# A change to a kernel

A Trainium2 kernel in raw Bass. Each change is traced through the code before it is run; then its result is given, and at the end why.

## The inputs

The reference program's inputs, by name, type and shape:

~~~text
L0_attn_hidden_states: float32 [4, 512, 512]
L0_attn_q_weight: float32 [512, 512]
L0_attn_q_scale: float32 [512]
L0_attn_k_weight: float32 [128, 512]
L0_attn_k_scale: float32 [128]
L0_attn_v_weight: float32 [128, 512]
L0_attn_v_scale: float32 [128]
L0_attn_o_weight: float32 [512, 512]
L0_attn_o_scale: float32 [512]
L0_ffn_w1: float32 [1792, 512]
L0_ffn_mean_w1: float32 [1792, 512]
L0_ffn_w2: float32 [512, 1792]
L0_ffn_mean_w2: float32 [512, 1792]
L0_ffn_w3: float32 [1792, 512]
L0_ffn_mean_w3: float32 [1792, 512]
~~~

## The kernel

This version passes the check below. Parts that the changes do not touch are left out, as marked.

~~~python
import numpy as np
import concourse.bass as bass
from concourse import mybir
from contextlib import ExitStack
FP32 = mybir.dt.float32
FP32R = mybir.dt.float32r
BF16 = mybir.dt.bfloat16
I32 = mybir.dt.int32
I8 = mybir.dt.int8
ALU = mybir.AluOpType
ACT = mybir.ActivationFunctionType
AX = mybir.AxisListType
P = 128
BATCH, SEQ, HID = 4, 512, 512
HEADS, KV_HEADS = 32, 8
HEAD_DIM = HID // HEADS
REP = HEADS // KV_HEADS
GROUPS = BATCH * KV_HEADS
INTER = 1792
KT = HID // P
TT = SEQ // P
NT = BATCH * TT
IT = INTER // P
QT, KTILE, VTILE, OT = 0, 4, 5, 6
WTILES = 10
# ... lines 26 to 29 left out
SHIFT_MAX = 3e38
ROWS = 3 * HEAD_DIM
SHIFTED = ROWS + 2
HALF = 64
J_ORDER = (0, 2, 1, 3)
# ... lines 35 to 47 stand in the diff
Q_RING = 3
V_SLOTS = 3
def positive(eng, sem, value):
    if not isinstance(value, int) or value > 0:
        eng.wait_ge(sem, value)
def settle(eng):
    eng.nop(nofuse=True)
Y_RING = 2
RING = 4
class Chain:
    def __init__(self, eng, sem):
        self.eng, self.sem, self.base, self.k, self.saved = eng, sem, 0, 0, 0
# ... lines 60 to 69 left out
def decoder_layer(nc, x, q_w, q_s, k_w, k_s, v_w, v_s, o_w, o_s, w1, m1, w2, m2, w3, m3, out):
    ctx = ExitStack()
    def sem(name):
        return ctx.enter_context(nc.semaphore(name))
    def sems(name, n):
        return [sem(f"{name}{i}") for i in range(n)]
    def region(scope):
# ... lines 77 to 83 stand in the diff
    keep = region(ctx)
    ident = keep("ident", [P, P])
    ident16 = keep("ident16", [P, P], BF16)
# ... lines 87 to 89 left out
    fac_row = keep("fac_row", [P, 2, KT, P])
# ... lines 91 to 95 left out
    stage = [mid(f"stage{p}", [P, 3, HID]) for p in range(RING)]
    wn, mn = stage[0::2], stage[1::2]
# ... lines 98 to 100 left out
    q_slot = [mid(f"q_slot{s}", [P, 2, SEQ], FP32R) for s in range(4)]
    k_slot = [mid(f"k_slot{s}", [P, SEQ], FP32R) for s in range(4)]
# ... lines 103 to 112 left out
    with ExitStack() as scope:
        sb = region(scope)
        xn = sb("xn", [P, TT, HID])
        signs = sb("signs_qkv", [P, KT, BIT_IN], FP32R)
        scl = sb("scl", [P, WTILES])
        wstat = sb("wstat", [P, 6, WTILES])
# ... lines 119 to 124 left out
        q_hi = [sb(f"q_hi{s}", [P, SEQ], FP32R) for s in range(Q_RING)]
        q_lo = [sb(f"q_lo{s}", [P, SEQ], FP32R) for s in range(Q_RING)]
        g_mask = [sb(f"g_mask{p}", [P, SEQ], I32) for p in range(2)]
        g_alt = [sb(f"g_alt{p}", [P, SEQ]) for p in range(2)]
# ... lines 129 to 139 left out
    an = late("an", [P, TT, HID])
    ah = late("ah", [P, KT, SEQ], FP32R)
    al = late("al", [P, KT, SEQ], FP32R)
    x1 = late("x1", [P, TT, HID])
# ... lines 144 to 160 left out
    psum = ctx.enter_context(nc.psum_tensor("psum", [P, 8, 512], FP32))
    BANK = [psum[:, i, :] for i in range(8)]
    x_in = sems("x_in", BATCH)
# ... lines 164 to 166 left out
    wstat_ok = sem("wstat_ok")
    oscale_ok = sem("oscale_ok")
# ... lines 169 to 176 stand in the diff
    dve_ch = sem("dve_ch")
    xn_ok = sem("xn_ok")
    xT_ok = sem("xT_ok")
# ... lines 180 to 185 left out
    yq_ok = sem("yq_ok")
    mask_ok = sem("mask_ok")
    yg_ok = sem("yg_ok")
    qh_ok = sem("qh_ok")
    ql_ok = sem("ql_ok")
    part_out = sems("part_out", Q_RING)
    vT_mm = sem("vT_mm")
# ... lines 193 to 198 stand in the diff
    mT_ok = sem("mT_ok")
    sh_hi = sem("sh_hi")
# ... lines 201 to 207 left out
    fw_in = sems("fw_in", 2)
    fd_ok = sem("fd_ok")
    fabs_ok = sem("fabs_ok")
    fsgn_ok = sem("fsgn_ok")
    facc_ok = sem("facc_ok")
    sums_in = sem("sums_in")
    rec_out = sem("rec_out")
    an_in = sem("an_in")
    x_again = sem("x_again")
# ... lines 217 to 234 left out
    m_in = sems("m_in", RING)
# ... lines 236 to 250 left out
    res_ok = sem("res_ok")
    out_done = sem("out_done")
# ... lines 253 to 258 stand in the diff
    GATE, UP, DOWN = 0, 1, 2
    NORM_STEP = KT + TT
    LAG = 4
    MT = KTILE + 2
# ... lines 263 to 269 stand in the diff
        return (6, 7, 6, 7)[n] if isinstance(b, int) else (6, 7, GATE, UP)[n]
# ... lines 271 to 278 stand in the diff
                          q_dram[g, 2 * h:2 * h + 2].rearrange("j r t -> r j t")).then_inc(done, 16)
            eng.dma_start(k_slot[s][HALF * h:HALF * h + ROWS].bitcast(FP32), k_dram[g]).then_inc(done, 16)
    def beside(g, kt):
        b, at = g // KV_HEADS + 1, 4 * (g % KV_HEADS) + kt
        if b == BATCH:
            return ("project", PROJECT_AT.index(at)) if at in PROJECT_AT else None
        if XT_AT <= at < XT_AT + KT:
# ... lines 286 to 294 left out
        for kt in range(TT):
# ... lines 296 to 306 left out
    def ring_free(eng, user):
# ... lines 308 to 311 left out
        if kind == "max":
            eng.wait_ge(sh_lo, which[0] + 1)
        elif kind == "score":
            eng.wait_ge(exp_ok, score_number(*which) + 1)
        elif kind == "xT":
            eng.wait_ge(xe_ok, 4 * (which[0] - 1) + which[1] + 1)
        elif kind == "item" and which[2] == 0:
            eng.wait_ge(y0_ok, NI * (which[0] - 1) + which[1] + 1)
        elif kind == "item":
            eng.wait_ge(yq_ok, NI * which[0] + which[1] + 1)
        elif kind == "project":
            eng.wait_ge(oy_ok, which[0] + 1)
        else:
# ... lines 325 to 332 stand in the diff
            hi, lo = q_hi[c % Q_RING][:].bitcast(FP32), q_lo[c % Q_RING][:].bitcast(FP32)
            g = KV_HEADS * b + 2 * m
            def place(r):
                if i == 0:
                    return k_dram[KV_HEADS * b:KV_HEADS * (b + 1), r:r + HEAD_DIM, :]
                return q_dram[g:g + 2, :, r:r + HEAD_DIM, :].rearrange("g j d t -> (g j) d t")
            sp.wait_ge(qh_ok, c + 1)
            sp.dma_start(place((0, HEAD_DIM)[i == 0]), hi).then_inc(part_out[c % Q_RING], 16)
            sp.dma_start(place((HEAD_DIM, 2 * HEAD_DIM)[i == 0]), hi).then_inc(part_out[c % Q_RING], 16)
            sp.wait_ge(ql_ok, c + 1)
            sp.dma_start(place((2 * HEAD_DIM, 0)[i == 0]), lo).then_inc(part_out[c % Q_RING], 16)
        def group_stored(g):
# ... lines 345 to 371 stand in the diff
                sp.wait_ge(ready, g + 1)
                sp.dma_start(q_slot[s][r:P:HALF].bitcast(FP32).rearrange("h j (t c) -> h (j t) c", c=P),
                             shift[s % 2][:, part, :].bitcast(FP32)).then_inc(shift_in[s], 16)
        def store_values(g, s):
            sp.wait_ge(u_ok, g + 1)
            sp.dma_start(u_dram.rearrange("b k r c t -> (b k r c) t")[bass.ds(P * g, P)], u_sb[s % 2][:]
# ... lines 378 to 383 left out
        def load_tile(e, dst, sources, done):
            for k in range(2):
                sp.dma_start(dst[:, k, :], sources[k][bass.ds(e * P, P), :]).then_inc(done, 16)
            sp.dma_start(dst[:, 2, :].rearrange("p (t c) -> p t c", c=P),
                         sources[2][:, bass.ds(e * P, P)].rearrange("(t p) c -> p t c", p=P)).then_inc(done, 16)
        def load_sums(b):
            settle(sp)
            for k in range(KT):
# ... lines 392 to 418 stand in the diff
            if g < LAST_G:
                load_shift(g + 1, (s + 1) % 4)
            if g + 3 < GROUPS:
                positive(sp, t_mm, 16 * g)
                group_stored(g + 3)
                load_group(sp, g + 3, (s + 3) % 4, slot_in[(s + 3) % 4])
            if g > 0:
# ... lines 426 to 461 stand in the diff
        def store_residual(b):
            sp.wait_ge(x1_ok, 4 * (b + 1))
            settle(sp)
            sp.dma_start(x1_dram[bass.ds(4 * b, 4)].rearrange("t p c -> p t c"), x1[:]).then_inc(x1_out, 16)
        for e in range(RING, IT):
            sp.wait_ge(wT_mm, 3 * (e - RING + 1))
            load_tile(e, stage[e % RING], (m1, m3, m2), m_in[e % RING])
        store_residual(0)
        for p in range(2):
            sp.wait_ge(u_out[p], 16 * GROUPS // 2)
# ... lines 472 to 501 left out
    def _(pool):
# ... lines 503 to 517 left out
        for s in range(4):
            for h in range(2):
                nc.gpsimd.memset(k_slot[s][HALF * h + 32:HALF * h + HALF].bitcast(FP32), 1.0).then_inc(slot_init, 1)
        pool.wait_ge(slot_init, 8)
        for s in range(V_SLOTS):
            nc.gpsimd.memset(v_slot[s][:, :, HEAD_DIM:], 1.0).then_inc(slot_init, 1)
        nc.gpsimd.memset(dacc[:], 0.0).then_inc(facc_init, 1)
        def fill_values(g):
            nc.gpsimd.tensor_copy(v_slot[g % V_SLOTS][:, :, 0:HEAD_DIM], v_sb[:, g, :, :]).then_inc(vs_ok, 1)
        def norm_tokens(b, t):
# ... lines 528 to 530 left out
                pool.wait_ge(rstd_ok, b + 1)
            nc.gpsimd.tensor_scalar(xn[:, t, :], xn[:, t, :], mv[:, n, 0:1], rstd[:, n:n + 1],
# ... lines 533 to 538 stand in the diff
        for t in range(TT):
            norm_tokens(1, t)
        def split_tokens(b, kt):
            pool.wait_ge(xe_ok, 4 * (b - 1) + kt + 1)
            if kt == 0:
                pool.wait_ge(q_mm, NI * b)
            raw = xn[:, :, kt * P:(kt + 1) * P]
            hi, lo = [part[:, kt, :].rearrange("p (t c) -> p t c", c=P) for part in (xh, xl)]
            nc.gpsimd.tensor_copy(hi, raw).then_inc(xh_ok, 1)
            pool.wait_ge(xh_ok, 4 * b + kt + 1)
            nc.gpsimd.tensor_tensor(lo, raw, hi.bitcast(FP32), ALU.subtract).then_inc(xl_ok, 1)
        def guard_item(b, i):
            n, m = NI * b + i, ITEMS[i]
            y, alt, mask = yq[n % 2][:], g_alt[n % 2][:], g_mask[n % 2][:]
            pool.wait_ge(yq_ok, n + 1)
            if i == 1:
                pool.wait_ge(vT_mm, b)
            else:
                pool.wait_ge(ql_ok, 5 * b + (i - 1 if i else 0))
            nc.gpsimd.tensor_scalar(alt, y, GUARD, -GUARD, ALU.min, ALU.max).then_inc(mask_ok, 1)
            nc.gpsimd.tensor_scalar(mask, y, wstat[:, 4, m:m + 1], 0.0, ALU.mult, ALU.is_equal).then_inc(mask_ok, 1)
        def split_item(b, i):
            c, n = 5 * b + i, NI * b + i
            pool.wait_ge(yg_ok, n + 1)
            if c >= Q_RING:
                pool.wait_ge(part_out[c % Q_RING], STORES * (c // Q_RING))
            nc.gpsimd.tensor_copy(q_hi[c % Q_RING][:], g_alt[n % 2][:]).then_inc(qh_ok, 1)
            pool.wait_ge(qh_ok, c + 1)
            nc.gpsimd.tensor_tensor(q_lo[c % Q_RING][:], g_alt[n % 2][:], q_hi[c % Q_RING][:].bitcast(FP32), ALU.subtract
                                    ).then_inc(ql_ok, 1)
        def difference(e, k):
            if k == 0:
                pool.wait_ge(fw_in[e % 2], 96 * (e // 2 + 1))
            nc.gpsimd.tensor_tensor(wn[e % 2][:, k, :], wn[e % 2][:, k, :], mn[e % 2][:, k, :], ALU.subtract).then_inc(fd_ok, 1)
        def add_magnitude(e, k):
            pool.wait_ge(fabs_ok, 3 * e + k + 1)
            positive(pool, facc_ok, 3 * e + k - 2)
            nc.gpsimd.tensor_tensor(dacc[:, k, :], dacc[:, k, :], mn[e % 2][:, k, :], ALU.add).then_inc(facc_ok, 1)
        def pool_slice(g, kt):
            b, at = g // KV_HEADS, 4 * (g % KV_HEADS) + kt
            if kt == 3 and g + 2 < GROUPS:
                positive(pool, pv_mm, 4 * g)
                if (g + 2) % KV_HEADS == 0:
                    pool.wait_ge(v_ok, (g + 2) // KV_HEADS + 1)
                fill_values(g + 2)
            if b + 2 < BATCH and at in NORM_AT:
                norm_tokens(b + 2, NORM_AT.index(at))
            if b + 1 < BATCH:
                if SPLIT_AT <= at < SPLIT_AT + KT:
                    split_tokens(b + 1, at - SPLIT_AT)
                for i in range(NI):
                    if at == ITEM_AT[i] + GUARD_LAG:
                        guard_item(b + 1, i)
                    if at == ITEM_AT[i] + PRED_LAG and i < 5:
                        split_item(b + 1, i)
            for e in range(IT):
                if 0 <= 4 * g + kt - DIFF_AT[e] < 3:
                    difference(e, 4 * g + kt - DIFF_AT[e])
                if 0 <= 4 * g + kt - DIFF_AT[e] - SUM_LAG < 3:
                    add_magnitude(e, 4 * g + kt - DIFF_AT[e] - SUM_LAG)
        for g in range(GROUPS):
# ... lines 600 to 622 left out
    def _(act):
# ... lines 624 to 629 left out
        for src, t0, tiles in ((q_s, QT, 4), (k_s, KTILE, 1), (v_s, VTILE, 1), (o_s, OT, 4)):
            act.dma_start(scl[:, t0:t0 + tiles], src.rearrange("(t p) -> p t", p=P),
                          allow_slow_non_contiguous=True).then_inc(scl_in, 16)
        def sign_tile(m):
            nc.scalar.activation(w_sgn[:, m, :], w_nat[:, m, :], ACT.Sign, scale=wstat[:, 2, m:m + 1]).then_inc(sgn_ok, 1)
        def signs_out(m):
            n = SIGN_ORDER.index(m)
            act.wait_ge(sgnT_ok, n + 1)
            dst = signs[:, :, m * P:(m + 1) * P] if m < OT else signs_o[:, :, (m - OT) * P:(m - OT + 1) * P]
            src = BANK[SIGN_BANK[n % 2]].bitcast(BF16)[:, 0:HID].rearrange("p (t c) -> p t c", c=P)
            nc.scalar.activation(dst, src, ACT.Copy).then_inc(signs_ok, 1)
        def scale_item(b, i, bank, half=None):
            n = NI * b + i
            c = slice(0, SEQ) if half is None else slice(HSEQ * half, HSEQ * (half + 1))
            if half == 0:
                act.wait_ge(q0_mm, NI * (b - 1) + i + 1)
            else:
                act.wait_ge(q_mm, n + 1)
            positive(act, yg_ok, n + 1 - Y_RING)
            nc.scalar.activation(yq[n % 2][:, c], BANK[bank][:, c], ACT.Copy, scale=wstat[:, 3, ITEMS[i]:ITEMS[i] + 1]
                                 ).then_inc(y0_ok if half == 0 else yq_ok, 1)
        def hi_item(i):
            act.wait_ge(yg_ok, i + 1)
            if i >= Q_RING:
                act.wait_ge(part_out[i % Q_RING], STORES)
            nc.scalar.activation(q_hi[i % Q_RING][:], g_alt[i % 2][:], ACT.Copy).then_inc(qh_ok, 1)
        def values_out(b, bank):
            act.wait_ge(vT_mm, b + 1)
            nc.scalar.activation(v_sb[:, KV_HEADS * b:KV_HEADS * (b + 1), :, :],
                                 BANK[bank].rearrange("p (t h d) -> p h t d", t=TT, d=HEAD_DIM), ACT.Copy).then_inc(v_ok, 1)
        act.wait_ge(wstat_ok, 1)
        for m in (KTILE, VTILE):
            sign_tile(m)
        for m in (KTILE, VTILE):
            signs_out(m)
        for kt in range(KT):
            act.wait_ge(xT_ok, kt + 1)
            nc.scalar.activation(xh[:, kt, :], BANK[kt], ACT.Copy).then_inc(xh_ok, 1)
        act.wait_ge(wstat_ok, 2)
        for m in (QT, QT + 1):
            sign_tile(m)
        signs_out(QT)
        act.wait_ge(oscale_ok, 1)
        scale_item(0, 0, 4)
        signs_out(QT + 1)
        for m in (QT + 2, QT + 3):
            sign_tile(m)
        hi_item(0)
        for m in (QT + 2, QT + 3):
            signs_out(m)
        for i in range(1, NI):
            scale_item(0, i, 4 + i % 2)
            if i > 1:
                hi_item(i - 1)
        values_out(0, VT_BANK)
        act.wait_ge(wstat_ok, 3)
        for m in range(OT, WTILES):
# ... lines 687 to 692 stand in the diff
            if kind == "xT":
                kt = which[0]
                act.wait_ge(xT_ok, 4 * b + kt + 1)
                nc.scalar.activation(xn[:, :, kt * P:(kt + 1) * P], BANK[bank].rearrange("p (t c) -> p t c", c=P),
                                     ACT.Copy).then_inc(xe_ok, 1)
            elif kind == "item":
# ... lines 699 to 701 left out
        def hi_attended(b, kt):
            act.wait_ge(aT_ok, 4 * b + kt + 1)
            positive(act, o_mm, 4 * b)
            nc.scalar.activation(ah[:, kt, :], an[:, kt, :], ACT.Copy).then_inc(ah_ok, 1)
# ... lines 706 to 784 left out
    def _(dve):
        dve.nop(nofuse=True).then_inc(h_ok, CREDIT)
        dve.nop(nofuse=True).then_inc(hl_ok, CREDIT)
        dve.nop(nofuse=True).then_inc(res_ok, CREDIT)
        v = nc.vector
# ... lines 790 to 796 stand in the diff
            for t in range(TT * b, TT * (b + 1)):
                v.bn_aggr(mv[:, t, :], stats[:, t, :]).then_inc(stat_ch, 1)
            dve.wait_ge(stat_ch, 9 * b + 2 * TT)
            c = slice(TT * b, TT * (b + 1))
            v.tensor_scalar(ve[:, c], mv[:, c, 1], EPS, None, ALU.add).then_inc(stat_ch, 1)
        def weight_scales(n):
            t0, tiles = WEIGHT_SETS[n]
            c = slice(t0, t0 + tiles)
            dve.wait_ge(w_in[n], (32, 16, 16)[n])
            chain.link(v.tensor_reduce(wstat[:, 0, c], w_nat[:, c, :], AX.X, ALU.add, apply_absolute_value=True))
            chain.link(v.tensor_scalar(wstat[:, 1, c], wstat[:, 0, c], 1.0 / HID, 1e-8, ALU.mult, ALU.max))
            v.reciprocal(wstat[:, 2, c], wstat[:, 1, c]).then_inc(wstat_ok, 1)
        def output_scales(c):
            chain.link(v.tensor_tensor(wstat[:, 5, c], wstat[:, 1, c], scl[:, c], ALU.mult))
            chain.link(v.tensor_scalar(wstat[:, 0, c], wstat[:, 5, c], 0.0, 0.0, ALU.mult, ALU.is_equal))
            v.tensor_scalar(wstat[:, 4, c], wstat[:, 0, c], -1.0, 1.0, ALU.mult, ALU.add)
            v.tensor_scalar(wstat[:, 3, c], wstat[:, 5, c], -FLT_MAX, FLT_MAX, ALU.max, ALU.min).then_inc(oscale_ok, 1)
# ... lines 814 to 818 left out
        for t in range(TT):
            v.tensor_scalar(xn[:, t, :], xn[:, t, :], mv[:, t, 0:1], rstd[:, t:t + 1], ALU.subtract, ALU.mult).then_inc(xn_ok, 1)
# ... lines 821 to 823 left out
        dve.wait_ge(oscale_ok, 1)
        def select_item(b, i):
            n = NI * b + i
            dve.wait_ge(mask_ok, 2 * n + 2)
            settle(dve)
            v.copy_predicated(g_alt[n % 2][:], g_mask[n % 2][:], yq[n % 2][:]).then_inc(yg_ok, 1)
        def guard(i):
            y, alt, mask, m = yq[i % 2][:], g_alt[i % 2][:], g_mask[i % 2][:], ITEMS[i]
            dve.wait_ge(yq_ok, i + 1)
            if i >= 2:
                dve.wait_ge(ql_ok, i - 1)
            v.tensor_scalar(alt, y, GUARD, -GUARD, ALU.min, ALU.max).then_inc(mask_ok, 1)
            v.tensor_scalar(mask, y, wstat[:, 4, m:m + 1], 0.0, ALU.mult, ALU.is_equal).then_inc(mask_ok, 1)
            if i > 0:
                lo_item(i - 1)
            select_item(0, i)
        def lo_item(i):
            dve.wait_ge(qh_ok, i + 1)
            v.tensor_tensor(q_lo[i % Q_RING][:], g_alt[i % 2][:], q_hi[i % Q_RING][:].bitcast(FP32), ALU.subtract).then_inc(ql_ok, 1)
        for kt in range(KT):
            dve.wait_ge(xh_ok, kt + 1)
            v.tensor_tensor(xl[:, kt, :], BANK[kt], xh[:, kt, :].bitcast(FP32), ALU.subtract).then_inc(xl_ok, 1)
        for i in range(NI):
            guard(i)
        weight_scales(2)
        output_scales(slice(OT, WTILES))
        def maxima(nn):
            g, q, jj = nn // 8, nn % 8 // 2, nn % 2
            dve.wait_ge(s_mm, nn + 1)
            pair = psum[:, 2 * jj:2 * jj + 2, :]
            column = nmx[g % 2][:].rearrange("p (h j t) -> p h j t", h=2, j=2)[:, :, jj, q]
            v.tensor_reduce(column, pair, AX.X, ALU.max, negate=True).then_inc(s_max, 1)
        def split_shift(g):
# ... lines 857 to 859 left out
            src = BANK[ring_bank(("max", g))][0:REP * TT, 0:P]
            v.tensor_scalar(shift[g % 2][:, 0, :], src, -SHIFT_MAX, SHIFT_MAX, ALU.max, ALU.min).then_inc(sh_hi, 1)
            dve.wait_ge(sh_hi, g + 1)
            v.scalar_tensor_tensor(shift[g % 2][:, 1, :], src, -SHIFT_MAX, shift[g % 2][:, 0, :].bitcast(FP32),
                                   ALU.max, ALU.subtract).then_inc(sh_lo, 1)
# ... lines 865 to 867 left out
        def attended(b, kt):
            if kt == 0:
                dve.wait_ge(an_in, 128 * (b + 1))
            v.tensor_tensor(an[:, kt, :], an[:, kt, :], al[:, kt, :].bitcast(FP32), ALU.mult).then_inc(aT_ok, 1)
        def lo_attended(b, kt):
            dve.wait_ge(ah_ok, 4 * b + kt + 1)
            v.tensor_tensor(al[:, kt, :], an[:, kt, :], ah[:, kt, :].bitcast(FP32), ALU.subtract).then_inc(al_ok, 1)
        def lo_norm(b, kt):
            dve.wait_ge(fxh_ok, 4 * b + kt + 1)
            v.tensor_tensor(fxl[:, kt, :], BANK[norm_bank(b, kt)], fxh[:, kt, :].bitcast(FP32), ALU.subtract
                            ).then_inc(fxl_ok, 1)
# ... lines 879 to 885 stand in the diff
        def guard_output(chain):
            y = oy[:]
# ... lines 888 to 890 left out
            chain.link(v.scalar_tensor_tensor(o_mask[:], y, 0.0, row[1], ALU.mult, ALU.is_equal))
        def add_output(b, t, chain):
# ... lines 893 to 899 stand in the diff
        def residual(b, t, chain):
            scale_output(b, t, 6 + t % 2)
            guard_output(chain)
            add_output(b, t, chain)
        def second_norm(b, chain):
            settle(dve)
            for t in range(TT):
                last = v.bn_aggr(mv2[:, t, :], st2[:, t, :])
# ... lines 908 to 922 left out
        def dve_slice(g, kt):
            b, at = g // KV_HEADS, 4 * (g % KV_HEADS) + kt
# ... lines 925 to 944 left out
            if b == BATCH - 1:
                if ATTENDED_AT <= at < ATTENDED_AT + KT:
                    attended(0, at - ATTENDED_AT)
                if ATTENDED_AT + 2 <= at < ATTENDED_AT + 2 + KT:
                    lo_attended(0, at - ATTENDED_AT - 2)
                if at - 2 in PROJECT_AT:
                    guard_output(c_chain)
                if at - 3 in PROJECT_AT:
                    add_output(0, PROJECT_AT.index(at - 3), c_chain)
            if 4 * g + kt == TOTALS_SLICE:
# ... lines 955 to 967 stand in the diff
        second_norm(0, c_chain)
        dve.wait_ge(coeff_ok, 1)
        dve.wait_ge(fsgn_ok, 3 * IT)
        for e in range(IT):
            slot = e % RING
            dve.wait_ge(m_in[slot], 48 * (e // RING + 1))
# ... lines 974 to 1029 left out
    def _(pe):
        pe.nop(nofuse=True).then_inc(d_mm, CREDIT)
        mm, tr = nc.tensor.matmul, nc.tensor.transpose
        pe.wait_ge(const_ok, 5)
        def transpose_signs(m):
            n = SIGN_ORDER.index(m)
            pe.wait_ge(sgn_ok, n + 1)
            positive(pe, signs_ok, n - 1)
            for kt in range(KT):
                last = tr(BANK[SIGN_BANK[n % 2]].bitcast(BF16)[:, kt * P:(kt + 1) * P], w_sgn[:, m, kt * P:(kt + 1) * P], ident16[:])
            last.then_inc(sgnT_ok, 1)
        def transpose_tokens(b, kt, bank):
            for t in range(TT):
                last = tr(BANK[bank][:, t * P:(t + 1) * P], xn[:, t, kt * P:(kt + 1) * P], ident[:])
            last.then_inc(xT_ok, 1)
        def project_item(b, i, bank, half=None):
            m = ITEMS[i]
            w = slice(m * P, (m + 1) * P)
            c = slice(0, SEQ) if half is None else slice(HSEQ * half, HSEQ * (half + 1))
            for kt in range(KT):
                mm(BANK[bank][:, c], signs[:, kt, w], xh[:, kt, c], start=(kt == 0), stop=False)
                last = mm(BANK[bank][:, c], signs[:, kt, w], xl[:, kt, c], start=False, stop=(kt == KT - 1))
            last.then_inc(q0_mm if half == 0 else q_mm, 1)
        def transpose_values_in(b, bank):
            n = NI * (b + 1)
            pe.wait_ge(yg_ok, n)
            for t in range(TT):
                last = tr(BANK[bank][:, t * P:(t + 1) * P], g_alt[(n - 1) % 2][:, t * P:(t + 1) * P], ident[:])
            last.then_inc(vT_mm, 1)
        def first_item(i):
            positive(pe, yq_ok, i - 1)
            project_item(0, i, 4 + i % 2)
        for m in (KTILE, VTILE):
            transpose_signs(m)
        pe.wait_ge(xn_ok, TT)
        for kt in range(KT):
            transpose_tokens(0, kt, kt)
        pe.wait_ge(signs_ok, 1)
        pe.wait_ge(xl_ok, KT)
        first_item(0)
        for m in (QT, QT + 1):
            transpose_signs(m)
        pe.wait_ge(signs_ok, 3)
        first_item(1)
        for m in (QT + 2, QT + 3):
            transpose_signs(m)
        pe.wait_ge(signs_ok, OT)
# ... lines 1077 to 1088 stand in the diff
            if kind == "project":
                project(0, b, ring_bank(user))
                return
            if kind == "xT":
# ... lines 1093 to 1100 left out
                transpose_values_in(b, ring_bank(user))
        def scores(nn):
# ... lines 1103 to 1109 stand in the diff
                last = mm(BANK[2 * jj + h], q_slot[s][rows, jj, q * P:(q + 1) * P], k_slot[s][rows, :], start=True, stop=True)
            last.then_inc(s_mm, 1)
        def transpose_maxima(g):
            pe.wait_ge(s_max, 8 * g + 8)
            ring_free(pe, ("max", g))
            tr(BANK[ring_bank(("max", g))][0:REP * TT, 0:P], nmx[g % 2][:], ident[:]).then_inc(mT_ok, 1)
        def shifted_scores(g, kt, j):
# ... lines 1117 to 1120 left out
            h, jj = divmod(j, 2)
# ... lines 1122 to 1124 left out
        def weigh_values(g, kt):
# ... lines 1126 to 1129 left out
            for j in range(REP):
                last = mm(psum[32 * j:32 * j + 32, 6, :], v_slot[g % V_SLOTS][:, kt, :], probs[kt][:, j, :],
                          start=(kt == 0), stop=(kt == TT - 1))
            last.then_inc(pv_mm, 1)
        def project(b, t, bank):
# ... lines 1135 to 1139 left out
            for kt in range(KT):
                mm(BANK[bank], ah[:, kt, t * P:(t + 1) * P], signs_o[:, kt, :], start=(kt == 0), stop=False)
                last = mm(BANK[bank], al[:, kt, t * P:(t + 1) * P], signs_o[:, kt, :],
                          start=False, stop=(kt == KT - 1))
            last.then_inc(o_mm, 1)
        def transpose_norm(b, kt):
# ... lines 1146 to 1153 left out
            for t in range(TT):
                last = tr(BANK[norm_bank(b, kt)][:, t * P:(t + 1) * P], an[:, t, kt * P:(kt + 1) * P], ident[:])
            last.then_inc(x2T_mm, 1)
        def pe_slice(g, kt):
# ... lines 1158 to 1174 left out
            if 4 * g + kt == MEANS_SLICE:
                pe.wait_ge(dtot_ok, 1)
                pe.wait_ge(s_max, S_USES)
# ... lines 1178 to 1183 stand in the diff
            for kt in range(TT):
                pe_slice(g, kt)
        weigh_values(LAST_G, TT - 1)
        pe.wait_ge(u_ok, GROUPS)
        for e in range(IT):
            for k in range(3):
# ... lines 1190 to 1194 left out
                for t in range(TT):
                    last = tr(BANK[3 * (e % 2) + k][:, t * P:(t + 1) * P], stage[e % RING][:, k, t * P:(t + 1) * P], ident[:])
# ... lines 1197 to 1206 left out
        def gate_up(n, p, start=None):
            for k, (bank, used, done) in enumerate(((GATE, silu_ok, g_mm), (UP, h_ok, u_mm))):
                pe.wait_ge(wl_ok, 2 * n + k + 1)
                pe.wait_ge(used, CREDIT + n)
                for kt in range(KT):
                    c = slice(kt * P, (kt + 1) * P)
                    last = three(BANK[bank], wh[p][:, k, c], wl[p][:, k, c], fxh[:, kt, :], fxl[:, kt, :],
                                 kt == 0, kt == KT - 1)
                last.then_inc(done, 1)
        def down(n, p, first, final):
            pe.wait_ge(dl_ok, n + 1)
            pe.wait_ge(hl_ok, CREDIT + n + 1)
            for t in range(TT):
                c = slice(t * P, (t + 1) * P)
                last = three(BANK[DOWN + t], hh[p][:, c], hl[p][:, c], dh[p][:], dl[p][:], first, final)
# ... lines 1222 to 1268 left out
~~~

## The check

Each version is built for the chip and then run in the instruction-level simulator with its race detector on. The run must end, and the outputs must be finite and agree with the reference within bounds. A version can fail by a data race, a semaphore race, a deadlock, NaN or inf, wrong values, a read of memory that it has not written, or a refusal by the build. The simulator fills memory that was never written with NaN and refuses most reads of bytes that still belong to an earlier tile. The race detector takes semaphore waits and drains, with what follows from them, as order. Queue order serves between TensorE's matmuls and transposes, except in the row-tile case below; on another engine it does not order a compute instruction's write after an earlier compute instruction's read, whatever the distance. It also counts as data races, when nothing orders them, two engines on one PSUM bank and 32-partition quadrant, reads included; two matmuls from different row tiles of one tiling mode into one bank and quadrant; and two Pool instructions in which different Q7 cores both read or both write the same 16 partitions, the cores being counted from each operand's start partition. A wait on an engine's compute instruction covers its earlier compute instructions. Most reads of SBUF or PSUM bytes last written under another tensor's name are refused, padding included.

## Change 1, to the kernel above

~~~diff
--- before.py
+++ after.py
@@ -35,13 +35,14 @@
 RING3 = (4, 5, 7)
 ITEMS = (KTILE, QT, QT + 1, QT + 2, QT + 3, VTILE)
 SLICES = KV_HEADS * TT
-XT_AT, SPLIT_AT, STATS_AT, AGGR_AT = 0, 1, 12, 16
+XT_AT, SPLIT_AT, STATS_AT, AGGR_AT = 0, 1, 14, 18
 NORM_AT = (24, 26, 28, 30)
 ITEM_AT = tuple(5 + 3 * i for i in range(len(ITEMS)))
 GUARD_LAG, PRED_LAG = 2, 4
 VT_AT = 26
-INVERT_AT, ATTENDED_AT = 27, 4
-PROJECT_AT = (11, 16, 20, 26)
+STORE_AT = (8, 12, 16, 20, 24)
+INVERT_AT, ATTENDED_AT = 27, 9
+PROJECT_AT = (15, 19, 23, 27)
 HSEQ = SEQ // 2
 DIFF_AT = tuple(range(5, 112, 8))
 SIGN_LAG, ABS_LAG, SUM_LAG = 2, 5, 6
@@ -77,7 +78,6 @@
         return lambda name, shape, dt=FP32: scope.enter_context(nc.sbuf_tensor(name, shape, dt))
     q_dram = nc.dram_tensor("q_stack", [GROUPS, REP, ROWS, SEQ], FP32, kind="Internal").ap()
     k_dram = nc.dram_tensor("k_stack", [GROUPS, ROWS, SEQ], FP32, kind="Internal").ap()
-    fac_dram = nc.dram_tensor("factors", [2, WTILES, P], FP32, kind="Internal").ap()
     u_dram = nc.dram_tensor("weighted_values", [BATCH, KT, 2 * REP, 2 * HEAD_DIM, SEQ], FP32, kind="Internal").ap()
     rec_dram = nc.dram_tensor("reciprocals", [BATCH, HEADS, SEQ], FP32, kind="Internal").ap()
     x1_dram = nc.dram_tensor("residual", [NT, P, HID], FP32, kind="Internal").ap()
@@ -169,8 +169,8 @@
     sgn_ok = sem("sgn_ok")
     sgnT_ok = sem("sgnT_ok")
     signs_ok = sem("signs_ok")
-    fac_out = sem("fac_out")
-    fac_in = sem("fac_in")
+    fac_mm = sem("fac_mm")
+    fac_ok = sem("fac_ok")
     facc_init = sem("facc_init")
     stat_ch = sem("stat_ch")
     rstd_ok = sem("rstd_ok")
@@ -193,6 +193,7 @@
     v_ok = sem("v_ok")
     slot_in = sems("slot_in", 4)
     slot_init = sem("slot_init")
+    first_in = sem("first_in")
     vs_ok = sem("vs_ok")
     s_mm = sem("s_mm")
     s_max = sem("s_max")
@@ -253,6 +254,8 @@
     WEIGHT_SETS = ((KTILE, 2), (QT, 4), (OT, 4))
     SIGN_ORDER = (KTILE, VTILE, QT, QT + 1, QT + 2, QT + 3, OT, OT + 1, OT + 2, OT + 3)
     SIGN_BANK = (6, 7)
+    FAC_BANK = (4, 5)
+    FIRST_LOADS = 12 * 16
     VT_BANK = 4
     NI = len(ITEMS)
     LAST_G = GROUPS - 1
@@ -263,7 +266,7 @@
     CREDIT = 4
     S_AHEAD = 14
     S_USES = GROUPS * 8
-    TOTALS_SLICE, MEANS_SLICE, COEFF_SLICE = 119, 121, 122
+    TOTALS_SLICE, MEANS_SLICE, COEFF_SLICE = 119, 120, 121
     NORM_TILES = (1, 2)
     MEAN_BANK = 0
     def norm_bank(b, n):
@@ -271,8 +274,21 @@
     block = ctx.enter_context(nc.Block())
     SLOT_LOADS = 4 * 16
     STORES = 3 * 16
+    def loaded(g):
+        return SLOT_LOADS * (g // 4 + 1) + (FIRST_LOADS - SLOT_LOADS if g % 4 == 0 else 0)
     def stored(b, i):
         return STORES * ((5 * b + i) // Q_RING + 1)
+    def first_heads(eng, part, jj, done):
+        src = (q_hi, q_hi, q_lo)[part][1]
+        for h in range(2):
+            r = HALF * h + HEAD_DIM * part
+            eng.dma_start(q_slot[0][r:r + HEAD_DIM, jj, :].bitcast(FP32),
+                          src[HEAD_DIM * (2 * h + jj):HEAD_DIM * (2 * h + jj + 1)].bitcast(FP32)).then_inc(done, 16)
+    def first_keys(eng, part):
+        src = (q_lo, q_hi, q_hi)[part][0]
+        for h in range(2):
+            r = HALF * h + HEAD_DIM * part
+            eng.dma_start(k_slot[0][r:r + HEAD_DIM, :].bitcast(FP32), src[0:HEAD_DIM].bitcast(FP32)).then_inc(slot_in[0], 16)
     def load_group(eng, g, s, done):
         for h in range(2):
             eng.dma_start(q_slot[s][HALF * h:HALF * h + ROWS].bitcast(FP32),
@@ -325,8 +341,9 @@
             eng.wait_ge(v_ok, which[0] + 1)
     @block.sync
     def _(sp):
-        def load_tokens(b):
-            sp.dma_start(xn[:], x[b].rearrange("(t p) c -> p t c", p=P)).then_inc(x_in[b], 16)
+        def load_tokens(b, t0, tiles):
+            sp.dma_start(xn[:, t0:t0 + tiles, :], x[b].rearrange("(t p) c -> p t c", p=P)[:, t0:t0 + tiles, :]
+                         ).then_inc(x_in[b], 16)
         def store_item(b, i):
             c = 5 * b + i
             m = ITEMS[i]
@@ -345,27 +362,29 @@
             b, m = g // KV_HEADS, g % KV_HEADS // 2
             for i in (0, 1 + m):
                 sp.wait_ge(part_out[(5 * b + i) % Q_RING], stored(b, i))
-        load_tokens(0)
+        for t0 in range(0, TT, 2):
+            load_tokens(0, t0, 2)
         sp.wait_ge(w_in[1], 16)
         sp.dma_start(w_nat[:, OT:, :], o_w.rearrange("(t p) c -> p t c", p=P)).then_inc(w_in[2], 16)
-        sp.wait_ge(xT_ok, KT)
-        load_tokens(1)
+        sp.wait_ge(slot_init, 8 + V_SLOTS)
+        sp.wait_ge(qh_ok, 1)
+        first_keys(sp, 1)
+        first_keys(sp, 2)
+        sp.wait_ge(ql_ok, 1)
+        first_keys(sp, 0)
+        sp.wait_ge(qh_ok, 2)
+        for part in range(2):
+            first_heads(sp, part, 0, slot_in[0])
+        sp.wait_ge(ql_ok, 2)
+        first_heads(sp, 2, 0, slot_in[0])
         store_item(0, 0)
         store_item(0, 1)
-        sp.wait_ge(slot_init, 8 + V_SLOTS)
-        for g in range(2):
-            group_stored(g)
-            load_group(sp, g, g, slot_in[g])
+        sp.wait_ge(xT_ok, KT)
+        for t0 in range(0, TT, 2):
+            load_tokens(1, t0, 2)
+        group_stored(1)
+        load_group(sp, 1, 1, slot_in[1])
         store_item(0, 2)
-        def load_factors():
-            sp.wait_ge(oscale_ok, 2)
-            sp.dma_start(fac_dram.rearrange("a w p -> p a w"), wstat[:, 3:5, :],
-                         allow_slow_non_contiguous=True).then_inc(fac_out, 16)
-        def spread_factors():
-            sp.wait_ge(fac_out, 16)
-            sp.dma_start(fac_row[:].rearrange("p a t c -> p a (t c)"),
-                         fac_dram[:, OT:].rearrange("a w p -> a (w p)").unsqueeze(0).to_broadcast([P, 2, KT * P])
-                         ).then_inc(fac_in, 16)
         def load_shift(g, s):
             for part, ready in enumerate((sh_hi, sh_lo)):
                 r = ROWS + part
@@ -392,27 +411,39 @@
                 sp.dma_start(sums[2 * REP * TT * k:2 * REP * TT * (k + 1)],
                              u_dram[bass.ds(b, 1), k, :, HEAD_DIM, :].rearrange("o r (q t) -> (o r) q t", q=TT)
                              ).then_inc(sums_in, 16)
+        def load_residual(b, t0, tiles):
+            sp.dma_start(x1[:, t0:t0 + tiles, :], x[bass.ds(b, 1)].rearrange("o (t p) c -> (o p) t c", p=P)[:, t0:t0 + tiles, :]
+                         ).then_inc(x_again, 16)
+        def load_weighted(b, kt):
+            sp.dma_start(an[:, kt, :], u_dram[bass.ds(b, 1), kt].rearrange("o r c t -> (o r) c t")[:, 0:HEAD_DIM, :]
+                         ).then_inc(an_in, 16)
         def load_batch(b):
-            sp.dma_start(x1[:], x[bass.ds(b, 1)].rearrange("o (t p) c -> (o p) t c", p=P)).then_inc(x_again, 16)
+            for t0 in range(0, TT, 2):
+                load_residual(b, t0, 2)
             for kt in range(KT):
-                sp.dma_start(an[:, kt, :], u_dram[bass.ds(b, 1), kt].rearrange("o r c t -> (o r) c t")[:, 0:HEAD_DIM, :]
-                             ).then_inc(an_in, 16)
-        def load_reciprocals(b):
+                load_weighted(b, kt)
+        def store_reciprocals(b):
             sp.wait_ge(rec_ok, b + 1)
             settle(sp)
             sp.dma_start(rec_dram[bass.ds(b, 1)].rearrange("o h (q t) -> (o h q) t", q=TT), sums[:]).then_inc(rec_out, 16)
+        def spread_reciprocals(b, kt):
+            heads = rec_dram[bass.ds(b, 1), 2 * REP * kt:2 * REP * (kt + 1), :].rearrange("o h t -> (o h) t")
+            sp.dma_start(al[:, kt, :].bitcast(FP32), heads.unsqueeze(1).to_broadcast([2 * REP, HEAD_DIM, SEQ])
+                         ).then_inc(an_in, 16)
+        def load_reciprocals(b):
+            store_reciprocals(b)
             sp.wait_ge(rec_out, 16 * (b + 1))
             settle(sp)
             for kt in range(KT):
-                heads = rec_dram[bass.ds(b, 1), 2 * REP * kt:2 * REP * (kt + 1), :].rearrange("o h t -> (o h) t")
-                sp.dma_start(al[:, kt, :].bitcast(FP32), heads.unsqueeze(1).to_broadcast([2 * REP, HEAD_DIM, SEQ])
-                             ).then_inc(an_in, 16)
-        def load_difference(e):
-            if e >= 2:
-                sp.wait_ge(facc_ok, 3 * (e - 1))
-                sp.wait_ge(fsgn_ok, 3 * (e - 1))
-            load_tile(e, wn[e % 2], (w1, w3, w2), fw_in[e % 2])
-            load_tile(e, mn[e % 2], (m1, m3, m2), fw_in[e % 2])
+                spread_reciprocals(b, kt)
+        def load_difference(e, part):
+            if part == 0:
+                if e >= 2:
+                    sp.wait_ge(facc_ok, 3 * (e - 1))
+                    sp.wait_ge(fsgn_ok, 3 * (e - 1))
+                load_tile(e, wn[e % 2], (w1, w3, w2), fw_in[e % 2])
+            else:
+                load_tile(e, mn[e % 2], (m1, m3, m2), fw_in[e % 2])
         def sp_group(g):
             b, at = divmod(4 * g, SLICES)
             s = g % 4
@@ -426,36 +457,47 @@
                 store_values(g - 1, s + 3)
             if b + 1 < BATCH:
                 for i in range(5):
-                    if at <= ITEM_AT[i] + PRED_LAG + 3 < at + 4:
+                    if at == STORE_AT[i]:
                         store_item(b + 1, i)
             if b + 2 < BATCH and at == XT_AT + 4:
                 sp.wait_ge(xl_ok, KT * (b + 2))
-                load_tokens(b + 2)
-            if g < 2:
-                load_difference(g)
-            for e in range(2, IT):
-                if 4 * g - 2 < DIFF_AT[e - 2] + SUM_LAG + 3 <= 4 * g + 2:
-                    load_difference(e)
-            if g == 3:
-                load_factors()
-            if g == 5:
-                spread_factors()
+                load_tokens(b + 2, 0, 2)
+            if b + 2 < BATCH and at == XT_AT + 8:
+                load_tokens(b + 2, 2, 2)
+            if g == 0:
+                load_difference(0, 0)
+                load_difference(0, 1)
+            elif g % 2 == 1 and g // 2 + 1 < IT:
+                load_difference(g // 2 + 1, 0)
+            elif g % 2 == 0 and g // 2 < IT:
+                load_difference(g // 2, 1)
             if b == BATCH - 2 and at == SLICES - 12:
                 for p in range(2):
                     sp.wait_ge(u_out[p], 16 * KV_HEADS // 2)
                 load_sums(0)
             if b == BATCH - 2 and at == SLICES - 4:
+                store_reciprocals(0)
                 sp.wait_ge(v_ok, BATCH)
                 for i in range(2, 5):
                     sp.wait_ge(part_out[(5 * (BATCH - 1) + i) % Q_RING], stored(BATCH - 1, i))
-                load_batch(0)
-                load_reciprocals(0)
-            if g >= GROUPS - 2:
-                if g == GROUPS - 2:
-                    sp.wait_ge(facc_ok, 3 * IT)
-                    sp.wait_ge(fsgn_ok, 3 * IT)
-                for e in range(2 * (s - 2), 2 * (s - 1)):
-                    load_tile(e, stage[e], (m1, m3, m2), m_in[e])
+                load_weighted(0, 0)
+                load_weighted(0, 1)
+            if b == BATCH - 1 and at == 0:
+                sp.wait_ge(rec_out, 16)
+                load_weighted(0, 2)
+                load_weighted(0, 3)
+                spread_reciprocals(0, 0)
+            if b == BATCH - 1 and at == 4:
+                for kt in range(1, KT):
+                    spread_reciprocals(0, kt)
+            if b == BATCH - 1 and at == 8:
+                for t0 in range(0, TT, 2):
+                    load_residual(0, t0, 2)
+            if g >= GROUPS - 4:
+                e = g - GROUPS + 4
+                sp.wait_ge(facc_ok, 3 * (IT - 1 + e // 2))
+                sp.wait_ge(fsgn_ok, 3 * (IT - 1 + e // 2))
+                load_tile(e, stage[e], (m1, m3, m2), m_in[e])
         for g in range(GROUPS):
             sp_group(g)
         store_values(LAST_G, 3)
@@ -533,6 +575,11 @@
                                     ALU.subtract, ALU.mult).then_inc(xn_ok, 1)
         pool.wait_ge(slot_init, 8 + V_SLOTS)
         pool.wait_ge(facc_init, 1)
+        pool.wait_ge(qh_ok, 2)
+        for part in range(2):
+            first_heads(nc.gpsimd, part, 1, first_in)
+        pool.wait_ge(ql_ok, 2)
+        first_heads(nc.gpsimd, 2, 1, first_in)
         pool.wait_ge(v_ok, 1)
         fill_values(0)
         fill_values(1)
@@ -687,6 +734,9 @@
             sign_tile(m)
         for m in range(OT, WTILES):
             signs_out(m)
+        for a in range(2):
+            act.wait_ge(fac_mm, a + 1)
+            nc.scalar.activation(fac_row[:, a, :, :].rearrange("p t c -> p (t c)"), BANK[FAC_BANK[a]], ACT.Copy).then_inc(fac_ok, 1)
         def beside_out(user):
             kind, b, *which = user
             bank = ring_bank(user)
@@ -790,7 +840,7 @@
         chain = Chain(dve, dve_ch)
         def token_stats(b, t):
             if t == 0:
-                dve.wait_ge(x_in[b], 16)
+                dve.wait_ge(x_in[b], 32)
             v.bn_stats(stats[:, TT * b + t, :], xn[:, t, :]).then_inc(stat_ch, 1)
         def token_means(b):
             dve.wait_ge(stat_ch, 9 * b + TT)
@@ -879,7 +929,7 @@
         row = [fac_row[:, a, :, :].rearrange("p t c -> p (t c)") for a in range(2)]
         def scale_output(b, t, bank):
             if t == 0 and isinstance(b, int):
-                dve.wait_ge(fac_in, 16)
+                dve.wait_ge(fac_ok, 2)
             dve.wait_ge(o_mm, 4 * b + t + 1)
             v.tensor_tensor(oy[:], BANK[bank], row[0], ALU.mult).then_inc(oy_ok, 1)
             dve.wait_ge(oy_ok, 4 * b + t + 1)
@@ -893,7 +943,7 @@
             settle(dve)
             chain.link(v.copy_predicated(o_alt[:], o_mask[:], oy[:]))
             if t == 0:
-                dve.wait_ge(x_again, 16 * (b + 1))
+                dve.wait_ge(x_again, 32 * (b + 1))
             v.tensor_tensor(x1[:, t, :], x1[:, t, :], o_alt[:], ALU.add).then_inc(x1_ok, 1)
             dve.wait_ge(x1_ok, 4 * b + t + 1)
             chain.link(v.bn_stats(st2[:, t, :], x1[:, t, :]))
@@ -955,13 +1005,13 @@
                 weight_totals()
             if 4 * g + kt == COEFF_SLICE:
                 weight_means()
-        for i in range(TT):
-            token_stats(1, i)
-        token_means(1)
         for nn in range(S_AHEAD):
             maxima(nn)
             if nn == 8:
                 split_shift(0)
+            if 9 <= nn < 9 + TT:
+                token_stats(1, nn - 9)
+        token_means(1)
         for g in range(GROUPS):
             for kt in range(TT):
                 dve_slice(g, kt)
@@ -1077,12 +1127,18 @@
         for i in range(2, NI):
             first_item(i)
         transpose_values_in(0, VT_BANK)
-        for m in range(OT, WTILES):
-            transpose_signs(m)
-        pe.wait_ge(signs_ok, WTILES)
-        pe.wait_ge(yq_ok, NI)
-        pe.wait_ge(v_ok, 1)
-        pe.wait_ge(slot_init, 8 + V_SLOTS)
+        def output_signs():
+            for m in range(OT, WTILES):
+                transpose_signs(m)
+            pe.wait_ge(oscale_ok, 2)
+            pe.wait_ge(yq_ok, NI)
+            pe.wait_ge(v_ok, 1)
+            for a in range(2):
+                for t in range(KT):
+                    last = tr(BANK[FAC_BANK[a]][:, t * P:(t + 1) * P], wstat[:, 3 + a, OT + t:OT + t + 1].to_broadcast([P, P]), ident[:])
+                last.then_inc(fac_mm, 1)
+            pe.wait_ge(signs_ok, WTILES)
+            pe.wait_ge(fac_ok, 2)
         def beside_in(user):
             kind, b, *which = user
             ring_free(pe, user)
@@ -1103,7 +1159,9 @@
             g, q, jj = nn // 8, nn % 8 // 2, nn % 2
             s = g % 4
             if nn % 8 == 0:
-                pe.wait_ge(slot_in[s], SLOT_LOADS * (g // 4 + 1))
+                pe.wait_ge(slot_in[s], loaded(g))
+                if g == 0:
+                    pe.wait_ge(first_in, 96)
             positive(pe, s_max, nn - 1)
             for h in (1, 0):
                 rows = slice(HALF * h, HALF * h + ROWS)
@@ -1178,6 +1236,8 @@
                 mm(BANK[MEAN_BANK][:, 0:3], ones[:], dtot[:], start=True, stop=True).then_inc(ctot_mm, 1)
         for nn in range(S_AHEAD):
             scores(nn)
+            if nn == 3:
+                output_signs()
             if nn == 8:
                 transpose_maxima(0)
         for g in range(GROUPS):
~~~

### Trace

1. Hunks in order.
- Constants: `STATS_AT`, `AGGR_AT`, `ATTENDED_AT` and `PROJECT_AT` move; `STORE_AT` is new.
- `fac_dram`, `fac_out`, `fac_in` go; `fac_mm`, `fac_ok`, `first_in`, `FAC_BANK = (4, 5)`, `FIRST_LOADS = 192` come; the totals slices move.
- `loaded`, `first_heads`, `first_keys`: SBUF-to-SBUF copies from `q_hi`/`q_lo` into `q_slot[0]` and `k_slot[0]`.
- SP: `load_tokens` in two halves; group 0 loaded directly; factor loads removed; batch, difference and reciprocal loads spread over more groups.
- Pool: `first_heads(..., 1, first_in)`.
- ACT: copies banks 4 and 5 to `fac_row`.
- DVE: waits of 32 for `x_in` and `x_again`, `fac_ok`; `token_stats(1, ·)` moved in among the maxima.
- PE: `output_signs()` after `scores(3)`; `loaded(g)` and `first_in` waits.

2. Do the direct copies give the layout of the DRAM path? Item 0 stores `hi` at `k_dram` rows 16 and 32 and `lo` at row 0. `first_keys` uses `(q_lo, q_hi, q_hi)[part][0]` at row 16·part, the same. Item 1 stores `hi` at rows 0 and 16 and `lo` at 32; `first_heads` uses `(q_hi, q_hi, q_lo)[part][1]`. For group 0, `"(g j) d t"` puts head j at partitions 16j to 16j+15. `load_group` gives half h the heads 2h and 2h+1, and the source is `HEAD_DIM * (2 * h + jj)`. Layout agrees.

3. Counts. `first_keys`: 3 parts × 2 halves = 6 DMAs; `first_heads` with jj=0: 6 more. 12·16 = 192, and `loaded(0)` = 64 + 128 = 192. For g=4 it is 256 = 192 + 64. For g=1 it is 64. Pool's jj=1 copies: 6·16 = 96, matching `pe.wait_ge(first_in, 96)`. Counts close.

4. First write before read. `sp.wait_ge(slot_init, 8 + V_SLOTS)` puts the ones in `k_slot` before the key copies over rows 32 to 47. Sources: `qh_ok` 1, `ql_ok` 1, `qh_ok` 2, `ql_ok` 2 precede the respective reads on both queues. RAW is closed.

5. Does anything keep the ring slots alive until those new reads finish? The ring is `Q_RING = 3`. Item 3 reuses `q_hi[0]`; item 4 reuses `q_hi[1]`. The writer is ACT:
`if i >= Q_RING: act.wait_ge(part_out[i % Q_RING], STORES)`, then `nc.scalar.activation(q_hi[i % Q_RING][:], ...)`.
`STORES` is 48, exactly the three DMAs of `store_item`. The new copies increment `slot_in[0]` or `first_in`, so `part_out[1] >= 48` does not count them.

6. Is there an indirect order for `q_hi[1]`? The only printed waiter of `first_in` is PE in `scores(0)`, and `slot_in[0]` is likewise waited there. `scores(0)` follows every `first_item` and `transpose_values_in(0, VT_BANK)`, which waits `yg_ok` 6. ACT's `hi_item(4)` is called at loop trip i=5 and waits `yg_ok` 5 and `part_out[1]` 48. `yg_ok` 5 comes from DVE's `select_item(0, 4)`, which depends on `mask_ok` and `yq_ok` 5, then on ACT, then on PE's `first_item(4)`. None of these waits for `first_in`. So PE's wait comes too late in its own order to cover the write.

7. Could the SP stores cover it? Pool issues its copies on its own queue after `pool.wait_ge(qh_ok, 2)`; SP's `store_item(0, 1)` does not wait for Pool. Copies on partitions 16–31 and 48–63 of `q_hi[1]` are read there, and `hi_item(4)` writes all 128. For the SP copies, they are issued ahead of `store_item`, but the Trainium skill, on DMA, says that completion is not FIFO per issuing engine and that the ordering to rely on is the completion semaphore. The strongly ordered semaphore writes order only earlier writes on a given SDMA engine, and these 16-partition copies need not share all engines with the stores. Pool's queue lacks even the issue order. A write after a read is unordered.

8. The same for `q_lo[1]`: `lo_item(4)` on DVE waits `qh_ok` 5, which follows `hi_item(4)`, which does not wait for `first_in`. Pool's `first_heads(nc.gpsimd, 2, 1, first_in)` reads `q_lo[1]`. Also `q_hi[0]`/`q_lo[0]` against item 3, with the SP key copies. All are the same fault.

9. Factors. `tr(..., wstat[:, 3 + a, OT + t:...].to_broadcast([P, P]), ident[:])` gives out[m, n] = wstat[n], every row alike, which is the broadcast needed. Dtypes are fp32 throughout. Bank 4 was last read by `values_out` (`v_ok` 1) and bank 5 by the last `scale_item` (`yq_ok` 6); both are waited. `oscale_ok` 2 covers columns `OT:`. `fac_ok` 2 is awaited by PE and DVE. Sign banks 6 and 7 are separate from score banks 0–3. Closed.

10. Does moving `output_signs` after `scores(3)` deadlock? ACT reaches `sign_tile(m)` on `wstat_ok` 3, which DVE gives in `weight_scales(2)` before the maxima. DVE's maxima need only the issued scores. No cycle in the printed lines.

11. `token_means(1)` now follows `maxima(13)`. Pool's `norm_tokens(1, t)` waits for `rstd_ok`, but Pool's direct copies and `fill_values` come earlier. `scores(8)` needs `slot_in[1]`, for which SP waits `part_out` 48 of items 0 and 1 and `xT_ok` 4, both reachable. `x_in` and `x_again` get two DMAs each and are awaited at 32 per batch. Closed.

12. `STORE_AT = (8, 12, 16, 20, 24)`: splits fall at 9, 12, 15, 18, 21, so the stores follow them closely; item 4's slot needs item 1's store at 12, before 21. `load_difference` parts total 96 per tile, matching `96 * (e // 2 + 1)`. `load_weighted` and `spread_reciprocals` still give 8 DMAs, 128 for `an_in`. How `late` buffers overlie the earlier scope is left out.

13. Weighing. The reads of `q_hi[1]`/`q_lo[1]` by Pool's DMAs, and of ring slots 0 and 1 by SP's, have no completion that the next writer waits for. The semaphore graph is the same on every schedule, and the detector takes waits and drains, with what follows from them, as order. It occurs in the prologue, before any later output. Expected: a data race, first between a direct group-0 copy and the `hi_item(3)` or `hi_item(4)` write.

Verdict before the run: it fails with a data race (chance of passing: 10 in 100).

### Result

The version failed with a data race.

~~~text
RaceCondition: Single-core race (core 0)
WRITE(q_hi0) without proper synchronization with prior op READ(q_hi0) that updates slot_in0 to 64, but this WRITE only waited on slot_in0 >= 0. The prior op is SDMA packets on HWDGE queue of SP (qSPDynamicHW) engines 0,1,2,3,4,5,6,7,8,9,10,11,12,13,14,15 (#6 on engine 0).
Prior Instruction I-61 :  SP DMACopy out=[dt.float32@k_slot0_set+49152:[[512, 16], [1, 512]]] in=[dt.float32@q_hi0_set:[[512, 16], [1, 512]]] queue=qSPDynamicHW mode=Copy oob_is_err=True cce_op=AluOpType.bypass single_packet=False ant_dge_precooked=False  update:S[slot_in0]+=16
Current Instruction I-1644 : ACT Activation wait:S[part_out0]>=48 out=[dt.float32r@q_hi0_set:[[512, 128], [1, 512]]] in=[dt.float32@g_alt1_set:[[512, 128], [1, 512]], 0, 1, 0] func=ActivationFunctionType.Copy  update:S[qh_ok]++1
~~~

## Trying a fix

Steps 5 and 8 found this fault. The fourth direct copy, `first_keys(sp, 2)` with h=1, reads `q_hi0` and brings `slot_in0` to 64; `hi_item(3)` waits only for `part_out0` 48. Full `slot_in[0]` and `first_in` waits there also order both `lo_item` writes, through `qh_ok`.

~~~diff
--- before.py
+++ after.py
@@ -700,4 +700,6 @@
             if i >= Q_RING:
                 act.wait_ge(part_out[i % Q_RING], STORES)
+                act.wait_ge(slot_in[0], FIRST_LOADS)
+                act.wait_ge(first_in, 96)
             nc.scalar.activation(q_hi[i % Q_RING][:], g_alt[i % 2][:], ACT.Copy).then_inc(qh_ok, 1)
         def values_out(b, bank):
~~~

The counts 192 and 96 cover every direct copy, so the writes of items 3 and 4 into ring slots 0 and 1 follow all those reads. The copies need only `qh_ok` 2, `ql_ok` 2 and the initial memsets, none of which depends on `hi_item(3)`. Group 4's increments of `slot_in[0]` follow PE's wait for 192, so they are ordered after the counted ones. The main risk is a second fault hidden in the respread batch loads. Chance of passing: 76 in 100.

The patched version passed the check.

The run confirms that both waits clear the race and close no cycle; it was not run on a chip. The patch cures the fault, with more order than needed: `hi_item(3)` also waits for copies that read only slot 1, giving up that overlap. The forecast's "need only" is false: `sp.wait_ge(w_in[1], 16)` also precedes SP's copies. Its independence claim guesses at Pool's left-out lines.

## Why change 1 failed

The rule is that a compute instruction that writes a ring slot next needs completion order after every DMA that reads the slot. It comes from the check's race detector, which counts waits and what follows from them. In the kernel before the change `store_item`'s DMAs were the slot's only printed DMA readers, so `part_out` sufficed.

A chip could be harmed too (not run). The Trainium skill's DMA page orders earlier transfers before a later increment only on the same SDMA engine. The item 0 store's outer sizes 8 and 128 give k = 8 unless software splits them, while the message puts the copy on 16 engines, so engines 8–15 may still be reading. Pool's copies are on another queue, and nothing printed issues them before SP's stores.

The trace in hindsight. Step 5 decided it, and step 6 rightly ruled out an indirect order. Step 8 includes the reported pair, item 3 on `q_hi[0]`. Step 1 is loose in "the totals slices move": `TOTALS_SLICE` stays at 119, and only `MEANS_SLICE` and `COEFF_SLICE` move. Step 12 is false in "splits fall at 9, 12, 15, 18, 21, so the stores follow them closely": `STORE_AT` begins at 8, ahead of the split at 9, and its second value equals the split at 12; `store_item`'s waits on `qh_ok` and `ql_ok` supply the order. Step 12 also leaves the `late` overlay open as left out.

The second pairs, `q_hi[1]` and `q_lo[1]` against Pool's copies, are ordered in the patched version, whose `first_in` wait covers them. The first result confirms the SP doubt on slot 0; no run tested the Pool pairs alone.

To carry over. When a change adds a DMA reader to a ring slot, check that the slot's next compute writer is ordered after this reader's full completion, for instance by its own wait or through another wait, as `lo_item` is here through `qh_ok`; a count of the older readers alone need not show that.
